# A change to a kernel

A Trainium2 kernel in raw Bass. Each change is traced through the code before it is run; then its result is given, and at the end why.

## The inputs

From the reference program:

~~~python
kernel_name = 'mk_seq_postln_d1_jaxref_r8_8e675a'
~~~

The reference program's inputs, by name, type and shape:

~~~text
L0_attn_x: float32 [4, 512, 256]
L0_attn_Wq: float32 [256, 256]
L0_attn_bq: float32 [256]
L0_attn_Wk: float32 [256, 256]
L0_attn_bk: float32 [256]
L0_attn_Wv: float32 [256, 256]
L0_attn_bv: float32 [256]
L0_attn_Wo: float32 [256, 256]
L0_attn_bo: float32 [256]
L0_ffn_w_gate: float32 [256, 8]
L0_ffn_w_gate_up: float32 [8, 256, 256]
L0_ffn_w_down: float32 [8, 128, 256]
L0_ffn_w_sh_gate_up: float32 [256, 1024]
L0_ffn_w_sh_down: float32 [512, 256]
~~~

## The kernel

This version passes the check below. Parts that the changes do not touch are left out, as marked.

~~~python
from contextlib import ExitStack
import numpy as np
import concourse.bass as bass
from concourse import mybir
F32 = mybir.dt.float32
F32R = mybir.dt.float32r
BF16 = mybir.dt.bfloat16
I32 = mybir.dt.int32
U32 = mybir.dt.uint32
ALU = mybir.AluOpType
ACT = mybir.ActivationFunctionType
AX = mybir.AxisListType
P = 128
NB, SEQ, D = 4, 512, 256
KD = D // P
NH, DH = 16, 16
HB = P // DH
NE, TOPK, IM, IS = 8, 2, 128, 512
CS = IS // P
TB = SEQ // P
T = NB * TB
TOK = NB * SEQ
NT = -(-((TOK * TOPK + NE * (P - 1)) // P) // 4) * 4
NSLOT = NT * P
EPS_ATT, EPS_LN = 1e-6, 1e-5
AW = KD * 2 * D + KD * D + KD * D
WKV, WQ, WO = 0, KD * 2 * D, KD * 2 * D + KD * D
# ... lines 28 to 35 left out
DT = D + TAG
FILLS = 5
TAG_LOADS = 4
UNIT = 2
RING = 4
WORDS = NT // RING + 1
WORD_TILES = RING + 2
NTW = (WORDS + 1) * RING
E_BITS = (NE - 1).bit_length()
# ... lines 45 to 48 left out
C_IOTA = C_EPS + TB
C_TRI = C_IOTA + NE
# ... lines 51 to 53 left out
NC_ = C_FILL + TAG
RSQRT_MAGIC = 0x5F3759DF
def build(nc, xT, x, watt, batt, bq, wffn, wgate, consts, out):
# ... lines 57 to 59 left out
    with ctx:
        def sb(name, shape, dt=F32):
            return ctx.enter_context(nc.sbuf_tensor(name, shape, dt))
        def sem(name):
            return ctx.enter_context(nc.semaphore(name))
        cst = sb("cst", [P, NC_])
        tri = sb("tri", [P, P], BF16)
        ones = sb("ones", [P, P], BF16)
        one_f = sb("one_f", [33, P], F32R)
        b_row = sb("b_row", [33, 3 * D], F32R)
        bq_sb = sb("bq_sb", [P, KD])
        wg_sb = sb("wg_sb", [P, KD, NE])
        wa_hi = sb("wa_hi", [P, AW], F32R)
        wa_lo = sb("wa_lo", [P, AW], F32R)
# ... lines 74 to 76 left out
        xt_raw = sb("xt_raw", [P, 2, KD, SEQ])
        xt_hi = sb("xt_hi", [P, 2, KD, SEQ], F32R)
        xt_lo = sb("xt_lo", [P, 2, KD, SEQ], F32R)
        x1 = sb("x1", [P, T, DT])
# ... lines 81 to 94 left out
        nw = sb("nw", [P, 2, 4, TB])
# ... lines 96 to 100 left out
        hot_m = sb("hot_m", [P, T * NE], BF16)
# ... lines 102 to 109 left out
        te_f = sb("te_f", [P, NTW])
        tag = sb("tag", [P, NT, TAG])
        dst_f = sb("dst_f", [P, NT])
        dst = sb("dst", [P, NT], U32)
        te_w = sb("te_w", [1, WORDS])
        te_i = sb("te_i", [1, WORDS], I32)
        b_raw = k_sb[0:33, 0:3, :].rearrange("p a d -> p (a d)")
# ... lines 117 to 134 left out
        ident = cst[:, C_ID:C_ID + P]
        blk = cst[:, C_BLK:C_BLK + P]
        headm = cst[:, C_HEAD:C_HEAD + HB]
        bank = [ctx.enter_context(nc.psum_tensor(f"bank{i}", [P, 512], F32)) for i in range(8)]
        lg_bank = bank[7][:, 0:TB * NE]
        def x1t_bank(b, m):
            return bank[(4, 6)[m]] if b == NB - 1 else bank[2 + m]
        names = """b_cleared cst_in bias_in small_in watt_in0 watt_in1 watt_in2 res_in0 res_in1 res_in2 res_in3
            xt_in0 xt_in1 stage_in0 stage_in1 zero_in
            bf_ready bias_ready ones_ready kvw_split qw_split ow_split wf_split wf_staged_free
            xhi_ready xlo_ready kv_mm kv_out q_mm q_out kvp_mm kvm_out num_mm o_out ot_mm ot_hi_out ot_lo_out
            y_mm r_out x1_out x1t_mm x1f_out x1hi_out x1lo_out lg_mm lg_out
# ... lines 147 to 153 stand in the diff
        ey_st = [sem(f"ey_st{u}") for u in range(RING)]
        pair_in = [sem(f"pair_in{n}") for n in range(T // UNIT)]
        tag_in = [sem(f"tag_in{n}") for n in range(TAG_LOADS)]
        xt_in = [S["xt_in0"], S["xt_in1"]]
        stage_in = [S["stage_in0"], S["stage_in1"]]
        def rstd(v, link, h, fused):
            va, y, t, m = (nw[:, h, n, :] for n in range(4))
            link(v.tensor_scalar(va, mv[:, h, :, 1], EPS_LN, None, ALU.add))
            link(v.tensor_scalar(y.bitcast(I32), va.bitcast(I32), -0.5, float(RSQRT_MAGIC), ALU.mult, ALU.add))
            for _ in range(3):
                if fused:
                    link(v.scalar_tensor_tensor(t, y, -0.5, y, ALU.mult, ALU.mult))
                    link(v.tensor_tensor(t, t, va, ALU.mult))
                    link(v.scalar_tensor_tensor(y, t, 1.5, y, ALU.add, ALU.mult))
                else:
                    link(v.tensor_tensor(t, y, y, ALU.mult))
                    link(v.tensor_tensor(t, t, va, ALU.mult))
                    link(v.tensor_scalar(t, t, -0.5, 1.5, ALU.mult, ALU.add))
                    link(v.tensor_tensor(y, t, y, ALU.mult))
            if fused:
                return v.scalar_tensor_tensor(m, mv[:, h, :, 0], -1.0, y, ALU.mult, ALU.mult)
            link(v.tensor_tensor(m, mv[:, h, :, 0], y, ALU.mult))
            return v.tensor_scalar(m, m, -1.0, None, ALU.mult)
        block = ctx.enter_context(nc.Block())
        @block.sync
        def _(sp):
            def load_xt(b):
                sp.dma_start(xt_raw[:, b % 2], xT[b].rearrange("p (k n) -> p k n", k=KD)).then_inc(xt_in[b % 2], 16)
# ... lines 182 to 185 left out
            sp.dma_start(wa_raw[:, WKV:WQ], watt[:, WKV:WQ]).then_inc(S["watt_in0"], 16)
            sp.dma_start(wa_raw[:, WQ:WO], watt[:, WQ:WO]).then_inc(S["watt_in1"], 16)
            load_xt(1)
            sp.dma_start(wa_raw[:, WO:AW], watt[:, WO:AW]).then_inc(S["watt_in2"], 16)
# ... lines 190 to 195 left out
            for i in range(NCH):
                if i < FILLS:
                    if i == 0:
                        sp.wait_ge(S["fill_made"], 1)
                    n = NT // FILLS
                    sp.dma_start(x_scat[i * n * P:(i + 1) * n * P, :].rearrange("(a p) d -> p a d", p=P),
                                 fill.unsqueeze(1).broadcast_to([P, n, DT])).then_inc(S["zero_in"], 16)
                if i == 6:
# ... lines 204 to 211 stand in the diff
                load_chunk(i)
            for b in range(NB):
                sp.wait_ge(S[f"scattered{b}"], 16 * TOPK * TB)
# ... lines 215 to 220 left out
            for n in range(TAG_LOADS):
                j = slice(n * NT // TAG_LOADS, (n + 1) * NT // TAG_LOADS)
                sp.dma_start(tag[:, j, :], x_scat.rearrange("(t p) d -> p t d", p=P)[:, j, D:DT]).then_inc(tag_in[n], 16)
            with sp.Fori(0, NT // RING - 1) as i:
                for v in range(RING):
                    load_tile(i * RING + (RING + v), v)
            for u in range(RING):
                sp.wait_ge(ey_st[u], 16 * (NT // RING))
            for n in range(T // UNIT):
                if n >= PAIRS:
                    sp.wait_ge(S["acc_out"], UNIT * (n - PAIRS + 1))
                rows = slice(2 * n * UNIT * P, 2 * (n + 1) * UNIT * P)
                sp.dma_start(pair[n % PAIRS].rearrange("p i j d -> p i (j d)"),
                             y_scat[rows, :].rearrange("(i p j) d -> p i (j d)", p=P, j=TOPK)).then_inc(pair_in[n], 16)
            for b in range(NB):
                sp.wait_ge(S["fin_out"], TB * (b + 1))
                sp.dma_start(out[b].rearrange("(t p) d -> p t d", p=P), x1[:, b * TB:(b + 1) * TB, 0:D]
                             ).then_inc(S["stored"], 16)
            sp.wait_ge(S["stored"], 16 * NB)
        @block.tensor
        def _(pe):
            mm = nc.tensor.matmul
            def split3(o, w_hi, w_lo, m_hi, m_lo, start, stop):
                mm(o, w_hi, m_hi, start=start, stop=False)
                mm(o, w_hi, m_lo, start=False, stop=False)
                return mm(o, w_lo, m_hi, start=False, stop=stop)
            def proj_kv(b, t):
                i = b * TB + t
                if t == 0:
                    pe.wait_ge(S["xhi_ready"], b + 1)
                    pe.wait_ge(S["xlo_ready"], b + 1)
# ... lines 252 to 272 stand in the diff
                        last = split3(o, wa_hi[:, w], wa_lo[:, w], xt_hi[:, b % 2, k, :], xt_lo[:, b % 2, k, :],
                                      k == 0, k == KD - 1)
                    last.then_inc(S["q_mm"], 1)
            def k_t_v(b):
                pe.wait_ge(S["kv_out"], TB * (b + 1))
                if b >= 1:
                    pe.wait_ge(S["ot_hi_out"], KD * (b - 1) + 1)
                    pe.wait_ge(S["ot_lo_out"], KD * (b - 1) + 1)
                for m in range(KD):
                    o = bank[4][:, m * (P + 1):(m + 1) * (P + 1)]
                    for t in range(TB):
                        last = mm(o, k_sb[:, t, m * P:(m + 1) * P], v_sb[:, t, m, :],
                                  start=(t == 0), stop=(t == TB - 1))
                last.then_inc(S["kvp_mm"], 1)
            def attend(b, ts):
                pe.wait_ge(S["kvm_out"], b + 1)
                pe.wait_ge(S["q_out"], KD * (b + 1))
                for t in ts:
# ... lines 291 to 295 left out
                    for m in range(KD):
                        last = mm(o[:, m * (P + HB):(m + 1) * (P + HB)], q_t[:, m, t * P:(t + 1) * P], kvm[:, m, :],
                                  start=True, stop=True)
                    last.then_inc(S["num_mm"], 1)
            def o_transposed(b):
                if b >= 1:
                    pe.wait_ge(S["ot_lo_out"], KD * b)
                if b >= 2:
                    pe.wait_ge(S["lg_out"], b - 1)
                for t in range(TB):
                    pe.wait_ge(S["o_out"], TB * b + t + 1)
                    for m in range(KD):
                        last = nc.tensor.transpose(bank[(4, 7)[m]][:, t * P:(t + 1) * P],
                                                   o_sb[:, t, m * P:(m + 1) * P], ident)
                last.then_inc(S["ot_mm"], 1)
            def proj_o(b):
                pe.wait_ge(S["ot_hi_out"], KD * (b + 1))
                pe.wait_ge(S["ot_lo_out"], KD * (b + 1))
                if b == 0:
                    pe.wait_ge(S["ow_split"], 2)
                for t in range(TB):
                    if t >= 2:
                        pe.wait_ge(S["r_out"], TB * b + t - 1)
                    o = bank[5 + t % 2][:, 0:D]
                    mm(o, one_f[:, :], b_row[:, 2 * D:3 * D], start=True, stop=False)
                    for k in range(KD):
                        c = slice(t * P, (t + 1) * P)
                        w = slice(WO + k * D, WO + (k + 1) * D)
                        last = split3(o, ot_hi[:, k, c], ot_lo[:, k, c], wa_hi[:, w], wa_lo[:, w], False, k == KD - 1)
# ... lines 325 to 332 stand in the diff
                                                   x1[:, b * TB + t, m * P:(m + 1) * P], ident)
                last.then_inc(S["x1t_mm"], 1)
            def router(b):
                pe.wait_ge(S["x1f_out"], KD * (b + 1))
                pe.wait_ge(S["ot_lo_out"], KD * min(b + 2, NB))
                if b >= 1:
                    pe.wait_ge(S["lg_out"], b)
                for t in range(TB):
                    for k in range(KD):
                        last = mm(lg_bank[:, t * NE:(t + 1) * NE], x1_t[:, k, t * P:(t + 1) * P], wg_sb[:, k, :],
                                  start=(k == 0), stop=(k == KD - 1))
# ... lines 344 to 372 stand in the diff
                for t in range(TB):
                    if b >= 1:
                        pe.wait_ge(S["sres_out"], TB * (b - 1) + 2 * (t // 2) + 2)
                    o = bank[5 + t // 2][:, (t % 2) * D:(t % 2 + 1) * D]
                    for c in range(CS):
                        w = slice(SH_DN + c * D, SH_DN + (c + 1) * D)
                        n = slice(t * P, (t + 1) * P)
# ... lines 380 to 391 stand in the diff
                more = b + 1 < NB
                k_t_v(b)
                if more:
                    proj_kv(b + 1, 0)
                    proj_kv(b + 1, 1)
                else:
                    pe.wait_ge(S["kv_out"], T)
                    pe.wait_ge(S["wf_split"], 2 * (EX // CHUNK))
                    shared_gu(0, 0)
                attend(b, range(0, 2))
# ... lines 402 to 429 stand in the diff
            for b in (1, 2):
                shared_gu(b, 2)
                shared_gu(b, 3)
                if b < 2:
                    shared_gu(b + 1, 0)
                    shared_gu(b + 1, 1)
                shared_dn(b)
            def e_transposed(j, u, rounds, first=False):
# ... lines 438 to 440 left out
                o = bank[(4, 7)[u % 2]]
                for k in range(KD):
                    last = nc.tensor.transpose(o[:, k * P:(k + 1) * P], xg[:, u, k * P:(k + 1) * P], ident)
                last.then_inc(S["xt_e_mm"], 1)
            def weights_of(q):
                word = pe.value_load(te_i[0:1, bass.ds(q, 1)], min_val=0, max_val=(1 << (E_BITS * WORD_TILES)) - 1)
                return [((word >> (E_BITS * n)) & (NE - 1)) * EX_W + EX for n in range(WORD_TILES)]
            def e_gate_up(j, u, w, first=False):
# ... lines 449 to 453 left out
                for k in range(KD):
                    at = w + k * 2 * IM
                    last = split3(o, xe_hi[:, u % 2, k, :], xe_lo[:, u % 2, k, :], wf_hi[:, bass.ds(at, 2 * IM)],
                                  wf_lo[:, bass.ds(at, 2 * IM)], k == 0, k == KD - 1)
                last.then_inc(S["egu_mm"], 1)
            def e_h_transposed(j, u, first=False):
# ... lines 460 to 462 left out
                nc.tensor.transpose(bank[2 + u % 2][:, 0:P], eh[:, u % 2, :], ident).then_inc(S["eht_mm"], 1)
            def e_down(j, u, w, first=False):
# ... lines 465 to 468 left out
                at = w + KD * 2 * IM
                split3(bank[5 + u % 2][:, 0:D], he_hi[:, u % 2, :], he_lo[:, u % 2, :], wf_hi[:, bass.ds(at, D)],
                       wf_lo[:, bass.ds(at, D)], True, True).then_inc(S["ey_mm"], 1)
# ... lines 472 to 486 left out
            for i in range(NT // RING - 1):
                at = weights_of(i + 1)
# ... lines 489 to 494 left out
            at = weights_of(WORDS - 1)
# ... lines 496 to 501 left out
            pe.wait_ge(S["ey_out"], NT)
# ... lines 503 to 506 left out
        def _(act):
            copy, activation = nc.scalar.copy, nc.scalar.activation
            chain = [0]
            def link(ins):
                chain[0] += 1
                ins.then_inc(S["act_chain"], 1)
                act.wait_ge(S["act_chain"], chain[0])
            act.wait_ge(S["b_cleared"], 1)
            act.dma_start(b_raw[0:1, :], batt).then_inc(S["bias_in"], 16)
            act.dma_start(b_raw[32:33, :], batt).then_inc(S["bias_in"], 16)
            act.dma_start(cst[:, :], consts).then_inc(S["cst_in"], 16)
            act.dma_start(bq_sb[:, :], bq).then_inc(S["small_in"], 16)
            act.dma_start(wg_sb[:, :, :], wgate).then_inc(S["small_in"], 16)
            def split_x_hi(b):
                act.wait_ge(xt_in[b % 2], 16 * (b // 2 + 1))
                if b >= 2:
                    act.wait_ge(S["q_mm"], KD * (b - 1))
                for k in range(KD):
                    last = copy(xt_hi[:, b % 2, k, :], xt_raw[:, b % 2, k, :])
                last.then_inc(S["xhi_ready"], 1)
            def kv_out(b, t):
                act.wait_ge(S["kv_mm"], b * TB + t + 1)
                if b >= 1 and t == 0:
                    act.wait_ge(S["kvp_mm"], b)
                o = bank[t % 2]
                activation(k_sb[:, t, :], o[:, 0:D], ACT.Relu, scale=cst[:, C_DEC + t:C_DEC + t + 1])
                copy(v_sb[:, t, :, 0:P], o[:, D:2 * D].rearrange("p (k n) -> p k n", k=KD)).then_inc(S["kv_out"], 1)
            def q_out(b):
                for m in range(KD):
# ... lines 536 to 538 left out
                    activation(q_t[:, m, :], bank[2 + m][:, :], ACT.Relu, bias=bq_sb[:, m:m + 1]).then_inc(S["q_out"], 1)
            def ot_hi_out(b):
                act.wait_ge(S["ot_mm"], b + 1)
                if b >= 1:
# ... lines 543 to 548 stand in the diff
                    act.wait_ge(S["zero_in"], 16 * FILLS)
                if b >= 1:
                    act.wait_ge(S["lg_mm"], b)
                    act.wait_ge(S["x1lo_out"], KD * b)
                for m in range(KD):
                    copy(x1_t[:, m, :], x1t_bank(b, m)[:, :]).then_inc(S["x1f_out"], 1)
                act.wait_ge(S["x1f_out"], KD * (b + 1))
                for m in range(KD):
                    copy(x1t_hi[:, b, m, :], x1_t[:, m, :]).then_inc(S["x1hi_out"], 1)
            def shared_sg(b, c):
                i = b * CS + c
                act.wait_ge(S["sgu_mm"], i + 1)
                if i >= 2:
                    act.wait_ge(S["sh_out"], i - 1)
                activation(sg[:, i % 2, :], bank[2 * (i % 2)][:, :], ACT.Silu).then_inc(S["sg_out"], 1)
# ... lines 564 to 569 left out
            split_x_hi(0)
# ... lines 571 to 573 left out
            split_x_hi(1)
            act.wait_ge(S["small_in"], 32)
            q_out(0)
            for b in range(NB - 1):
# ... lines 578 to 597 stand in the diff
            shared_hh(0, 3)
            shared_sg(1, 0)
            shared_sg(1, 1)
# ... lines 601 to 611 left out
            def e_x_hi(j, u, first=False):
# ... lines 613 to 615 left out
                copy(xe_hi[:, u % 2, :, :], bank[(4, 7)[u % 2]][:, 0:KD * P].rearrange("p (k n) -> p k n", k=KD)
                     ).then_inc(S["xe_hi_out"], 1)
            def e_silu(j, u, first=False):
# ... lines 619 to 621 left out
                activation(eg[:, u % 2, :], bank[u % 2][:, 0:IM], ACT.Silu).then_inc(S["eg_out"], 1)
            def e_h_hi(j, u, first=False):
# ... lines 624 to 626 left out
                copy(he_hi[:, u % 2, :], bank[2 + u % 2][:, 0:P]).then_inc(S["he_hi_out"], 1)
            def e_y(j, u, rounds):
# ... lines 629 to 631 left out
                copy(ey[:, u, :], bank[5 + u % 2][:, 0:D]).then_inc(S["ey_out"], 1)
            act.wait_ge(S["y_mm"], T)
            act.wait_ge(S["lg_mm"], NB)
            act.wait_ge(S["x1lo_out"], KD * NB)
# ... lines 636 to 651 left out
            with act.Fori(0, NT // RING - 2) as i:
# ... lines 653 to 658 left out
            for s in range(NT - 3, NT + 1):
                if s + 2 < NT:
                    e_x_hi(s + 2, (s + 2) % RING)
                if s + 1 < NT:
                    e_silu(s + 1, (s + 1) % RING)
                if s < NT:
                    e_h_hi(s, s % RING)
                e_y(s - 1, (s - 1) % RING, (s - 1) // RING)
            def apply_norm(b, t):
                act.wait_ge(S["ln_out"], b + 1)
                r = x1[:, b * TB + t, 0:D]
                activation(r, r, ACT.Identity, scale=nw[:, b % 2, 1, t:t + 1], bias=nw[:, b % 2, 3, t:t + 1]
                           ).then_inc(S["fin_out"], 1)
            for c in range(CS):
                shared_sg(3, c)
                shared_hh(3, c)
            for b in range(NB):
# ... lines 676 to 678 left out
        def _(dve):
            v = nc.vector
            chain = [0]
            def link(*instructions):
                for ins in instructions:
# ... lines 684 to 690 stand in the diff
            v.memset(b_raw[:, :], 0.0).then_inc(S["b_cleared"], 1)
            v.memset(v_sb[:, :, :, P:P + 1], 1.0)
            link(v.memset(one_f[:, :].bitcast(F32), 0.0))
            link(v.memset(one_f[0:1, :].bitcast(F32), 1.0))
            v.memset(one_f[32:33, :].bitcast(F32), 1.0).then_inc(S["ones_ready"], 1)
# ... lines 696 to 714 stand in the diff
                    dve.wait_ge(S["num_mm"], TB * b)
                for m in range(KD):
                    o = bank[4][:, m * (P + 1):(m + 1) * (P + 1)]
                    v.tensor_tensor(kvm[:, m, 0:P], o[:, 0:P], blk, ALU.mult)
                    last = v.tensor_scalar(kvm[:, m, P:P + HB], headm, o[:, P:P + 1], None, ALU.mult)
                last.then_inc(S["kvm_out"], 1)
            def o_out(b, t):
                dve.wait_ge(S["num_mm"], TB * b + t + 1)
                o = bank[5 + t % 2][:, 0:KD * (P + HB)].rearrange("p (k n) -> p k n", k=KD)
                zt = z[:, t % 2]
                link(v.tensor_scalar(zt, o[:, :, P:P + HB], cst[:, C_EPS + t:C_EPS + t + 1], None, ALU.add))
# ... lines 726 to 728 left out
                for m in range(KD):
                    last = v.tensor_tensor(
                        o_sb[:, t, m * P:(m + 1) * P].rearrange("p (h e) -> p h e", h=HB),
                        o[:, m, 0:P].rearrange("p (h e) -> p h e", h=HB),
                        zt[:, m, :].unsqueeze(2).broadcast_to([P, HB, DH]), ALU.mult)
                last.then_inc(S["o_out"], 1)
            def ot_lo_out(b):
                if b >= 1:
                    dve.wait_ge(S["y_mm"], TB * b)
                for m in range(KD):
                    dve.wait_ge(S["ot_hi_out"], KD * b + m + 1)
                    v.tensor_tensor(ot_lo[:, m, :], bank[(4, 7)[m]][:, :], ot_hi[:, m, :].bitcast(F32),
                                    ALU.subtract).then_inc(S["ot_lo_out"], 1)
            def r_out(b, t):
# ... lines 743 to 745 left out
                r = x1[:, b * TB + t, 0:D]
                v.tensor_tensor(r, bank[5 + t % 2][:, 0:D], r, ALU.add).then_inc(S["r_out"], 1)
                dve.wait_ge(S["r_out"], TB * b + t + 1)
                link(v.bn_stats(stat[:, t, :], r))
                return v.bn_aggr(mv[:, 0, t, :], stat[:, t, :])
            def moments(b):
# ... lines 752 to 764 stand in the diff
                v.tensor_copy(logit[:, ts, :], lg_bank.rearrange("p (t e) -> p t e", t=TB)
                              ).then_inc(S["lg_out"], 1)
                dve.wait_ge(S["lg_out"], b + 1)
                for t in range(b * TB, (b + 1) * TB):
                    link(v.max(top_v[:, t, :], logit[:, t, :]))
                    last = v.max_index(top_i[:, t, :], top_v[:, t, :], logit[:, t, :])
                link(last)
            def shared_h(b, c):
# ... lines 773 to 777 left out
                v.tensor_tensor(hf[:, i % 2, :], bank[2 * (i % 2) + 1][:, :], sg[:, i % 2, :], ALU.mult
                                ).then_inc(S["sh_out"], 1)
            def shared_lo(b, c):
                i = b * CS + c
                dve.wait_ge(S["shh_out"], i + 1)
                v.tensor_tensor(hh_lo[:, c, :], hf[:, i % 2, :], hh_hi[:, c, :].bitcast(F32), ALU.subtract
                                ).then_inc(S["shl_out"], 1)
            def shared_out(b):
                for t in range(TB):
                    if t % 2 == 0:
                        dve.wait_ge(S["sdn_mm"], 2 * b + t // 2 + 1)
                    r = x1[:, b * TB + t, 0:D]
                    if t == 0:
                        dve.wait_ge(S[f"scattered{b}"], 16 * TOPK * TB)
                    v.tensor_tensor(r, bank[5 + t // 2][:, (t % 2) * D:(t % 2 + 1) * D], r, ALU.add
                                    ).then_inc(S["sres_out"], 1)
            def route():
                link(v.tensor_copy(ix_f[:, :, :], top_i[:, :, 0:TOPK]))
                v.tensor_copy(x1[:, :, D], cst[:, C_TOK:C_TOK + T]).then_inc(S["tags_out"], 1)
                v.tensor_copy(x1[:, :, D + 1], ix_f[:, :, 0]).then_inc(S["tags_out"], 1)
                iota = cst[:, C_IOTA:C_IOTA + NE].unsqueeze(1).broadcast_to([P, T, NE])
                for j in range(TOPK):
                    link(v.tensor_tensor(hot[:, j, :].rearrange("p (t e) -> p t e", t=T), iota,
                                         ix_f[:, :, j:j + 1].broadcast_to([P, T, NE]), ALU.is_equal))
                v.tensor_tensor(hot_m[:, :], hot[:, 0, :], hot[:, 1, :], ALU.add).then_inc(S["hot_out"], 1)
                v.tensor_tensor(wtmp[:, 0, :], top_v[:, :, 1], top_v[:, :, 0], ALU.subtract).then_inc(S["tail_norm"], 1)
# ... lines 804 to 810 stand in the diff
                link(v.tensor_tensor_scan(c[:, 2, :], c[:, 1, :], c[:, 0, :], 0.0, ALU.mult, ALU.add))
                link(v.tensor_tensor(c[:, 3, :], c[:, 2, :], c[:, 0, :], ALU.subtract))
                link(v.tensor_scalar(c[:, 4, :], c[:, 3, :], float(P), None, ALU.mult))
                link(v.tensor_tensor(pos[:, :].rearrange("p (t e) -> p t e", t=T),
                                     bank[4][:, 0:T * NE].rearrange("p (t e) -> p t e", t=T),
                                     c[:, 4, :].unsqueeze(1).broadcast_to([P, T, NE]), ALU.add))
                for j in range(TOPK):
                    link(v.tensor_tensor(hot[:, j, :], hot[:, j, :], pos[:, :], ALU.mult))
                    link(v.tensor_reduce(slot_f[:, j, :], hot[:, j, :].rearrange("p (t e) -> p t e", t=T), AX.X, ALU.add))
                v.tensor_copy(slot[:, :, :], slot_f[:, :, :]).then_inc(S["slots_out"], 1)
                link(v.tensor_tensor(te_c[:, :, :], c[:, 2, :].unsqueeze(1).broadcast_to([P, NTW, NE]),
                                     cst[:, C_TILE:C_TILE + NTW].unsqueeze(2).broadcast_to([P, NTW, NE]), ALU.is_le))
                link(v.tensor_reduce(te_f[:, :], te_c[:, :, :], AX.X, ALU.add))
                link(v.tensor_scalar(te_f[:, :], te_f[:, :], float(NE - 1), None, ALU.min))
                def column(n):
                    return te_f[0:1, :].rearrange("p (q w) -> p q w", w=RING)[:, n // RING:n // RING + WORDS, n % RING]
                link(v.tensor_copy(te_w[:, :], column(WORD_TILES - 1)))
                for n in reversed(range(WORD_TILES - 1)):
                    dst = te_w if n else te_i
                    ins = v.scalar_tensor_tensor(dst[:, :], te_w[:, :], float(1 << E_BITS), column(n), ALU.mult, ALU.add)
                    if n:
                        link(ins)
                ins.then_inc(S["te_out"], 1)
                dve.wait_ge(S["exp_out"], 1)
                link(v.tensor_scalar(wtmp[:, 2, :], wtmp[:, 1, :], 1.0, None, ALU.add))
                link(v.reciprocal(w_top[:, 0, :], wtmp[:, 2, :]))
                link(v.tensor_tensor(w_top[:, 1, :], wtmp[:, 1, :], w_top[:, 0, :], ALU.mult))
            for b in range(NB - 1):
                kvm_out(b)
# ... lines 840 to 846 stand in the diff
                moments(b)
            b = NB - 1
            kvm_out(b)
# ... lines 850 to 856 stand in the diff
            top_two(b - 2)
            shared_h(0, 0)
# ... lines 859 to 865 stand in the diff
            shared_h(0, 2)
            top_two(b)
            route()
# ... lines 869 to 874 left out
            for b in (1, 2):
# ... lines 876 to 879 left out
                    shared_lo(b, c)
                shared_out(b - 1)
                if b < 2:
# ... lines 883 to 893 stand in the diff
                    dve.wait_ge(S["egu_mm"], j - 1)
                v.tensor_tensor(xe_lo[:, u % 2, :, :],
                                bank[(4, 7)[u % 2]][:, 0:KD * P].rearrange("p (k n) -> p k n", k=KD),
                                xe_hi[:, u % 2, :, :].bitcast(F32), ALU.subtract).then_inc(S["xe_lo_out"], 1)
            def e_h(j, u, first=False):
# ... lines 899 to 901 left out
                v.tensor_tensor(eh[:, u % 2, :], bank[u % 2][:, IM:2 * IM], eg[:, u % 2, :], ALU.mult
                                ).then_inc(S["eh_out"], 1)
            def e_h_lo(j, u, first=False):
# ... lines 905 to 907 left out
                v.tensor_tensor(he_lo[:, u % 2, :], bank[2 + u % 2][:, 0:P], he_hi[:, u % 2, :].bitcast(F32),
                                ALU.subtract).then_inc(S["he_lo_out"], 1)
# ... lines 910 to 913 left out
            e_h(1, 1, first=True)
            e_h_lo(0, 0, first=True)
# ... lines 916 to 921 stand in the diff
                    e_x_lo(s + 2, w)
                    e_h(s + 1, (w + 3) % RING)
                    e_h_lo(s, (w + 2) % RING)
            e_h(NT - 1, (NT - 1) % RING)
            for s in (NT - 2, NT - 1):
                e_h_lo(s, s % RING)
            def combine(n):
# ... lines 929 to 932 left out
                link(*(v.scalar_tensor_tensor(x1[:, i, 0:D], y[:, i % UNIT, 0, :], w_top[:, 0, i:i + 1],
                                              x1[:, i, 0:D], ALU.mult, ALU.add) for i in tiles))
                for i in tiles:
                    v.scalar_tensor_tensor(x1[:, i, 0:D], y[:, i % UNIT, 1, :], w_top[:, 1, i:i + 1],
                                           x1[:, i, 0:D], ALU.mult, ALU.add).then_inc(S["acc_out"], 1)
                for i in tiles:
                    dve.wait_ge(S["acc_out"], i + 1)
                    ins = v.bn_stats(stat[:, i % TB, :], x1[:, i, 0:D])
                    if i == tiles[-1]:
                        link(ins)
                    else:
                        ins.then_inc(S["stat_out"], 1)
                dve.wait_ge(S["stat_out"], n + 1)
                b = tiles[0] // TB
                if b >= 2:
                    dve.wait_ge(S["ln_out"], b - 1)
                for i in tiles:
                    v.bn_aggr(mv[:, b % 2, i % TB, :], stat[:, i % TB, :]).then_inc(S["bn_out"], 1)
# ... lines 951 to 955 left out
                    combine(next(units))
            for n in range(CS - 1, T // UNIT - UNIT):
                combine(next(units))
# ... lines 959 to 964 stand in the diff
            g.memset(fill[:, 0:D], 0.0).then_inc(S["pool_chain"], 1)
            pool.wait_ge(S["cst_in"], 16)
            g.tensor_copy(fill[:, D:DT], cst[:, C_FILL:C_FILL + TAG]).then_inc(S["pool_chain"], 1)
            pool.wait_ge(S["pool_chain"], 2)
            pool.sem_inc(S["fill_made"], 1)
            def split_x_lo(b):
                pool.wait_ge(S["xhi_ready"], b + 1)
                for k in range(KD):
                    last = g.tensor_tensor(xt_lo[:, b % 2, k, :], xt_raw[:, b % 2, k, :],
                                           xt_hi[:, b % 2, k, :].bitcast(F32), ALU.subtract)
                last.then_inc(S["xlo_ready"], 1)
            def split_chunk(i):
                pool.wait_ge(stage_in[i % 2], 16 * (i // 2 + 1))
                c = slice(i * CHUNK, (i + 1) * CHUNK)
                g.tensor_copy(wf_hi[:, c], stage[:, i % 2, :]).then_inc(S["wf_split"], 1)
                pool.wait_ge(S["wf_split"], 2 * i + 1)
                g.tensor_tensor(wf_lo[:, c], stage[:, i % 2, :], wf_hi[:, c].bitcast(F32), ALU.subtract
                                ).then_inc(S["wf_split"], 1)
            def x1_lo(b):
                pool.wait_ge(S["x1hi_out"], KD * (b + 1))
                for m in range(KD):
# ... lines 986 to 992 stand in the diff
                for n in range(per):
# ... lines 994 to 1003 stand in the diff
            pool.wait_ge(S["tags_out"], 2)
            pool.wait_ge(S["x1_out"], T)
            for t in range(T):
                for j in range(TOPK):
                    pool.indirect_dma_start(out=x_scat, out_offset=bass.IndirectOffsetOnAxis(ap=slot[:, j, t:t + 1], axis=0),
                                            in_=x1[:, t, :], in_offset=None).then_inc(S[f"scattered{t // TB}"], 16)
            def send(j, u):
                pool.wait_ge(S["ey_out"], j + 1)
# ... lines 1012 to 1026 stand in the diff
                rstd(g, link, b % 2, fused=False).then_inc(S["ln_out"], 1)
def constants():
    p = np.arange(P)
# ... lines 1030 to 1036 left out
    c[:, C_IOTA:C_IOTA + NE] = np.arange(NE)
    c[:, C_TRI:C_TRI + P] = p[:, None] < p[None, :]
    c[:, C_TILE:C_TILE + NTW] = np.arange(NTW) - (RING - 1)
    c[:, C_TOK:C_TOK + T] = 2 * (np.arange(T)[None, :] * P + p[:, None])
    c[:, C_FILL:C_FILL + TAG] = np.stack([2 * (TOK + p), -np.ones(P)], axis=1)
# ... lines 1042 to 1070 left out
~~~

## The check

Each version is built for the chip and then run in the instruction-level simulator with its race detector on. The run must end, and the outputs must be finite and agree with the reference within bounds. A version can fail by a data race, a semaphore race, a deadlock, NaN or inf, wrong values, a read of memory that it has not written, or a refusal by the build. The simulator fills memory that was never written with NaN and refuses most reads of bytes that still belong to an earlier tile.

## Change 1, to the kernel above

~~~diff
--- before.py
+++ after.py
@@ -147,7 +147,7 @@
             hot_out rank_mm slots_out exp_in exp_out te_out scattered0 scattered1 scattered2 scattered3
             sgu_mm sg_out sh_out shh_out shl_out sdn_mm sres_out
             xt_e_mm xe_hi_out xe_lo_out egu_mm eg_out eh_out eht_mm he_hi_out he_lo_out ey_mm ey_out
-            fill_made tags_out dst_out bn_out mom_out acc_out stat_out ln_out fin_out stored
+            fill_made tags_out dst_out bn_out mom_out nw_out acc_out stat_out ln_out fin_out stored
             dve_chain pool_chain act_chain tail_norm""".split()
         S = {n: sem(n) for n in names}
         xg_in = [sem(f"xg_in{u}") for u in range(RING)]
@@ -204,8 +204,8 @@
                     sp.wait_ge(S["ow_split"], 2)
                     load_res(2)
                     load_res(3)
-                if i in (5, 8):
-                    b = 2 if i == 5 else 3
+                if i in (2, 6):
+                    b = 2 if i == 2 else 3
                     sp.wait_ge(S["xhi_ready"], b - 1)
                     sp.wait_ge(S["xlo_ready"], b - 1)
                     load_xt(b)
@@ -252,21 +252,24 @@
                 if i >= 2:
                     pe.wait_ge(S["kv_out"], i - 1)
                 o = bank[t % 2][:, :]
-                mm(o, one_f[:, :], b_row[:, 0:2 * D], start=True, stop=False)
                 for k in range(KD):
+                    if i == 0:
+                        pe.wait_ge(S["kvw_split"], k + 1)
                     c = slice(t * P, (t + 1) * P)
                     w = slice(WKV + k * 2 * D, WKV + (k + 1) * 2 * D)
-                    last = split3(o, xt_hi[:, b % 2, k, c], xt_lo[:, b % 2, k, c], wa_hi[:, w], wa_lo[:, w],
-                                  False, k == KD - 1)
-                last.then_inc(S["kv_mm"], 1)
-            def proj_q(b, ms):
+                    split3(o, xt_hi[:, b % 2, k, c], xt_lo[:, b % 2, k, c], wa_hi[:, w], wa_lo[:, w], k == 0, False)
+                if i == 0:
+                    pe.wait_ge(S["ones_ready"], 2)
+                    pe.wait_ge(S["bias_ready"], 1)
+                mm(o, one_f[:, :], b_row[:, 0:2 * D], start=False, stop=True).then_inc(S["kv_mm"], 1)
+            def proj_q(b):
                 if b == 0:
                     pe.wait_ge(S["qw_split"], 2)
-                for m in ms:
+                for m in range(KD):
                     if b >= 1:
                         pe.wait_ge(S["q_out"], KD * (b - 1) + m + 1)
-                    if b >= 2:
-                        pe.wait_ge(S["x1f_out"], KD * (b - 2) + m + 1)
+                    if b >= 3:
+                        pe.wait_ge(S["x1f_out"], KD * (b - 3) + m + 1)
                     o = bank[2 + m][:, :]
                     for k in range(KD):
                         w = slice(WQ + k * D + m * P, WQ + k * D + (m + 1) * P)
@@ -325,8 +328,8 @@
                     last.then_inc(S["y_mm"], 1)
             def x1_transposed(b):
                 pe.wait_ge(S["x1_out"], TB * (b + 1))
-                if b < NB - 1:
-                    pe.wait_ge(S["q_out"], KD * (b + 2))
+                if b < NB - 2:
+                    pe.wait_ge(S["q_out"], KD * (b + 3))
                 for t in range(TB):
                     for m in range(KD):
                         last = nc.tensor.transpose(x1t_bank(b, m)[:, t * P:(t + 1) * P],
@@ -344,29 +347,27 @@
                 last.then_inc(S["lg_mm"], 1)
             def ranks():
                 pe.wait_ge(S["hot_out"], 1)
-                o = bank[4][:, 0:T * NE]
-                mm(o, tri[:, :], hot_m[:, :], start=True, stop=False, skip_group_check=True)
-                for s in range(1, T):
-                    mm(o[:, s * NE:], ones[:, :], hot_m[:, 0:(T - s) * NE], start=False, stop=(s == T - 1),
-                       skip_group_check=True)
-                for t in range(T):
-                    last = mm(bank[7][:, 0:NE], ones[:, :], hot_m[:, t * NE:(t + 1) * NE],
-                              start=(t == 0), stop=(t == T - 1))
+                o = bank[4][:, 0:(T + 1) * NE]
+                mm(o[:, 0:T * NE], tri[:, :], hot_m[:, :], start=True, stop=False, skip_group_check=True)
+                for s in range(1, T + 1):
+                    last = mm(o[:, s * NE:], ones[:, :], hot_m[:, 0:(T + 1 - s) * NE], start=False, stop=(s == T),
+                              skip_group_check=True)
                 last.then_inc(S["rank_mm"], 1)
-            def shared_gu(b, c):
+            def shared_gu(b, c, part=None):
                 i = b * CS + c
                 if c == 0:
                     pe.wait_ge(S["x1hi_out"], KD * (b + 1))
                     pe.wait_ge(S["x1lo_out"], KD * (b + 1))
                 if i >= 2:
                     pe.wait_ge(S["sh_out"], i - 1)
-                for g in range(2):
+                for g in range(2) if part is None else (part,):
                     o = bank[2 * (i % 2) + g][:, :]
                     for k in range(KD):
                         w = slice(SH_GU + k * 2 * IS + g * IS + c * P, SH_GU + k * 2 * IS + g * IS + (c + 1) * P)
                         last = split3(o, wf_hi[:, w], wf_lo[:, w], x1t_hi[:, b, k, :], x1t_lo[:, b, k, :],
                                       k == 0, k == KD - 1)
-                last.then_inc(S["sgu_mm"], 1)
+                if part != 0:
+                    last.then_inc(S["sgu_mm"], 1)
             def shared_dn(b):
                 pe.wait_ge(S["shh_out"], CS * (b + 1))
                 pe.wait_ge(S["shl_out"], CS * (b + 1))
@@ -380,12 +381,9 @@
                         last = split3(o, hh_hi[:, c, n], hh_lo[:, c, n], wf_hi[:, w], wf_lo[:, w], c == 0, c == CS - 1)
                     if t % 2:
                         last.then_inc(S["sdn_mm"], 1)
-            pe.wait_ge(S["ones_ready"], 2)
-            pe.wait_ge(S["bias_ready"], 2)
-            pe.wait_ge(S["kvw_split"], 2)
             for t in range(TB):
                 proj_kv(0, t)
-            proj_q(0, range(KD))
+            proj_q(0)
             pe.wait_ge(S["cst_in"], 16)
             pe.wait_ge(S["small_in"], 32)
             for b in range(NB):
@@ -402,28 +400,30 @@
                 if more:
                     proj_kv(b + 1, 2)
                     proj_kv(b + 1, 3)
-                if b >= 1:
+                else:
                     x1_transposed(b - 1)
                 attend(b, range(2, TB))
                 if more:
-                    proj_q(b + 1, [0])
-                else:
+                    proj_q(b + 1)
+                o_transposed(b)
+                if more and b >= 1:
+                    x1_transposed(b - 1)
+                if not more:
                     pe.wait_ge(S["x1f_out"], KD * (NB - 1))
                     shared_gu(0, 1)
-                o_transposed(b)
-                if more:
-                    proj_q(b + 1, [1])
                 proj_o(b)
                 if b >= 1:
                     router(b - 1)
             shared_gu(0, 2)
             x1_transposed(NB - 1)
-            shared_gu(0, 3)
+            shared_gu(0, 3, part=0)
             router(NB - 1)
-            shared_gu(1, 0)
+            shared_gu(0, 3, part=1)
+            shared_gu(1, 0, part=0)
             pe.wait_ge(S["lg_out"], NB)
-            pe.wait_ge(S["bf_ready"], 2)
+            pe.wait_ge(S["bf_ready"], 1)
             ranks()
+            shared_gu(1, 0, part=1)
             shared_gu(1, 1)
             pe.wait_ge(S["r_out"], T)
             shared_dn(0)
@@ -543,6 +543,12 @@
                     act.wait_ge(S["y_mm"], TB * b)
                 for m in range(KD):
                     copy(ot_hi[:, m, :], bank[(4, 7)[m]][:, :]).then_inc(S["ot_hi_out"], 1)
+            def x1_apply(b):
+                act.wait_ge(S["nw_out"], b + 1)
+                for t in range(TB):
+                    r = x1[:, b * TB + t, 0:D]
+                    activation(r, r, ACT.Identity, scale=nw[:, 0, 1, t:t + 1], bias=nw[:, 0, 3, t:t + 1]
+                               ).then_inc(S["x1_out"], 1)
             def x1f_out(b):
                 act.wait_ge(S["x1t_mm"], b + 1)
                 if b == 0:
@@ -578,20 +584,24 @@
                 for t in range(TB):
                     kv_out(b + 1, t)
                 if b >= 1:
-                    x1f_out(b - 1)
+                    x1_apply(b - 1)
+                if b + 2 < NB:
+                    split_x_hi(b + 2)
                 q_out(b + 1)
                 ot_hi_out(b)
-                if b + 2 < NB:
-                    split_x_hi(b + 2)
+                if b >= 1:
+                    x1f_out(b - 1)
             act.wait_ge(S["q_mm"], KD * NB)
             act.wait_ge(S["xlo_ready"], NB)
             shared_sg(0, 0)
+            x1_apply(NB - 2)
             x1f_out(NB - 2)
+            ot_hi_out(NB - 1)
             shared_sg(0, 1)
-            ot_hi_out(NB - 1)
             shared_hh(0, 0)
             shared_hh(0, 1)
             shared_sg(0, 2)
+            x1_apply(NB - 1)
             x1f_out(NB - 1)
             shared_hh(0, 2)
             shared_sg(0, 3)
@@ -684,7 +694,7 @@
                     chain[0] += 1
                     ins.then_inc(S["dve_chain"], 1)
                 dve.wait_ge(S["dve_chain"], chain[0])
-            def split_w(sem_in, at, n, hi_only=False):
+            def split_w(at, n):
                 raw = wa_raw[:, at:at + n]
                 link(v.tensor_copy(wa_hi[:, at:at + n], raw))
                 return v.tensor_tensor(wa_lo[:, at:at + n], raw, wa_hi[:, at:at + n].bitcast(F32), ALU.subtract)
@@ -696,19 +706,23 @@
             v.memset(ones[:, :], 1.0).then_inc(S["ones_ready"], 1)
             dve.wait_ge(S["watt_in0"], 16)
             for k in range(KD):
-                split_w(None, WKV + k * 2 * D, 2 * D).then_inc(S["kvw_split"], 1)
+                split_w(WKV + k * 2 * D, 2 * D).then_inc(S["kvw_split"], 1)
+            dve.wait_ge(S["xhi_ready"], 1)
+            for k in range(KD):
+                ins = v.tensor_tensor(xt_lo[:, 0, k, :], xt_raw[:, 0, k, :], xt_hi[:, 0, k, :].bitcast(F32), ALU.subtract)
+            ins.then_inc(S["xlo_ready"], 1)
             dve.wait_ge(S["bias_in"], 32)
             link(v.tensor_copy(b_row[:, :], b_raw[:, :]))
-            S_ = v.tensor_tensor(b_row[32:33, :], b_raw[32:33, :], b_row[32:33, :].bitcast(F32), ALU.subtract)
-            S_.then_inc(S["bias_ready"], 2)
+            v.tensor_tensor(b_row[32:33, :], b_raw[32:33, :], b_row[32:33, :].bitcast(F32), ALU.subtract
+                            ).then_inc(S["bias_ready"], 1)
             dve.wait_ge(S["watt_in1"], 16)
             for k in range(KD):
-                split_w(None, WQ + k * D, D).then_inc(S["qw_split"], 1)
+                split_w(WQ + k * D, D).then_inc(S["qw_split"], 1)
             dve.wait_ge(S["watt_in2"], 16)
             for k in range(KD):
-                split_w(None, WO + k * D, D).then_inc(S["ow_split"], 1)
+                split_w(WO + k * D, D).then_inc(S["ow_split"], 1)
             dve.wait_ge(S["cst_in"], 16)
-            v.tensor_copy(tri[:, :], cst[:, C_TRI:C_TRI + P]).then_inc(S["bf_ready"], 2)
+            v.tensor_copy(tri[:, :], cst[:, C_TRI:C_TRI + P]).then_inc(S["bf_ready"], 1)
             def kvm_out(b):
                 dve.wait_ge(S["kvp_mm"], b + 1)
                 if b >= 1:
@@ -752,13 +766,11 @@
                 for t in range(TB):
                     last = r_out(b, t)
                 last.then_inc(S["mom_out"], 1)
-            def x1_out(b):
+            def x1_norm(b):
                 dve.wait_ge(S["mom_out"], b + 1)
-                link(rstd(v, link, 0, fused=True))
-                for t in range(TB):
-                    r = x1[:, b * TB + t, 0:D]
-                    v.tensor_scalar(r, r, nw[:, 0, 1, t:t + 1], nw[:, 0, 3, t:t + 1], ALU.mult, ALU.add
-                                    ).then_inc(S["x1_out"], 1)
+                if b >= 1:
+                    dve.wait_ge(S["x1_out"], TB * b)
+                rstd(v, link, 0, fused=True).then_inc(S["nw_out"], 1)
             def top_two(b):
                 dve.wait_ge(S["lg_mm"], b + 1)
                 ts = slice(b * TB, (b + 1) * TB)
@@ -804,7 +816,7 @@
             def slots():
                 c, ct, ci = cnt, cnt_i, None
                 dve.wait_ge(S["rank_mm"], 1)
-                link(v.tensor_scalar(ct[:, 0, :], bank[7][:, 0:NE], float(P - 1), None, ALU.add))
+                link(v.tensor_scalar(ct[:, 0, :], bank[4][:, T * NE:(T + 1) * NE], float(P - 1), None, ALU.add))
                 link(v.tensor_scalar(ct[:, 1, :], ct[:, 0, :], P.bit_length() - 1, None, ALU.logical_shift_right))
                 link(v.tensor_copy(c[:, 0, :], ct[:, 1, :]))
                 link(v.memset(c[:, 1, :], 1.0))
@@ -840,7 +852,7 @@
                 for t in range(TB):
                     o_out(b, t)
                     if b >= 1 and t == 1:
-                        x1_out(b - 1)
+                        x1_norm(b - 1)
                 if b >= 2:
                     top_two(b - 2)
                 ot_lo_out(b)
@@ -850,7 +862,7 @@
             for t in range(TB):
                 o_out(b, t)
                 if t == 1:
-                    x1_out(b - 1)
+                    x1_norm(b - 1)
             dve.wait_ge(S["xhi_ready"], NB)
             dve.wait_ge(S["q_mm"], KD * NB)
             dve.wait_ge(S["xlo_ready"], NB)
@@ -859,7 +871,7 @@
             ot_lo_out(b)
             shared_h(0, 1)
             moments(b)
-            x1_out(b)
+            x1_norm(b)
             top_two(b - 1)
             shared_lo(0, 0)
             shared_lo(0, 1)
@@ -883,11 +895,6 @@
                     shared_h(b + 1, 0)
                     shared_h(b + 1, 1)
             shared_out(2)
-            for n in range(TAG_LOADS):
-                j = slice(n * NT // TAG_LOADS, (n + 1) * NT // TAG_LOADS)
-                dve.wait_ge(tag_in[n], 16)
-                link(v.tensor_tensor(dst_f[:, j], tag[:, j, 1], te_f[:, j.start + RING - 1:j.stop + RING - 1], ALU.not_equal))
-                v.tensor_tensor(dst[:, j], dst_f[:, j], tag[:, j, 0], ALU.add).then_inc(S["dst_out"], 1)
             def e_x_lo(j, u, first=False):
                 dve.wait_ge(S["xe_hi_out"], j + 1)
                 if not first:
@@ -916,6 +923,11 @@
             e_x_lo(3, 3)
             e_h(2, 2)
             e_h_lo(1, 1, first=True)
+            for n in range(TAG_LOADS):
+                j = slice(n * NT // TAG_LOADS, (n + 1) * NT // TAG_LOADS)
+                dve.wait_ge(tag_in[n], 16)
+                link(v.tensor_tensor(dst_f[:, j], tag[:, j, 1], te_f[:, j.start + RING - 1:j.stop + RING - 1], ALU.not_equal))
+                v.tensor_tensor(dst[:, j], dst_f[:, j], tag[:, j, 0], ALU.add).then_inc(S["dst_out"], 1)
             with dve.Fori(0, NT // RING - 1) as i:
                 for w in range(RING):
                     s = i * RING + (w + 2)
@@ -959,6 +971,10 @@
             shared_out(3)
             for n in units:
                 combine(n)
+            dve.wait_ge(S["bn_out"], T)
+            dve.wait_ge(S["fin_out"], TB * (NB - 2))
+            link(rstd(v, link, (NB - 1) % 2, fused=True))
+            v.sem_inc(S["ln_out"], 1)
         @block.gpsimd
         def _(pool):
             g = nc.gpsimd
@@ -986,7 +1002,6 @@
                     g.tensor_tensor(x1t_lo[:, b, m, :], x1_t[:, m, :], x1t_hi[:, b, m, :].bitcast(F32),
                                     ALU.subtract).then_inc(S["x1lo_out"], 1)
             per = -(-NCH // NB)
-            split_x_lo(0)
             split_x_lo(1)
             done = 0
             for b in range(NB):
@@ -994,10 +1009,10 @@
                     if done < NCH:
                         split_chunk(done)
                         done += 1
-                    if n == 1 and b >= 1:
+                    if n == 1 and b + 2 < NB:
+                        split_x_lo(b + 2)
+                    if n == 3 and b >= 1:
                         x1_lo(b - 1)
-                if b + 2 < NB:
-                    split_x_lo(b + 2)
             x1_lo(NB - 1)
             pool.wait_ge(S["zero_in"], 16 * FILLS)
             pool.wait_ge(S["slots_out"], 1)
@@ -1012,15 +1027,16 @@
                 pool.indirect_dma_start(out=y_scat, out_offset=bass.IndirectOffsetOnAxis(ap=dst[:, j:j + 1], axis=0),
                                         in_=ey[:, u, :], in_offset=None,
                                         bounds_check=2 * TOK - 1, oob_is_err=False).then_inc(ey_st[u], 16)
-            pool.wait_ge(S["dst_out"], TAG_LOADS)
             for j in range(NT):
+                if j % (NT // TAG_LOADS) == 0:
+                    pool.wait_ge(S["dst_out"], j // (NT // TAG_LOADS) + 1)
                 send(j, j % RING)
             chain = [2]
             def link(ins):
                 chain[0] += 1
                 ins.then_inc(S["pool_chain"], 1)
                 pool.wait_ge(S["pool_chain"], chain[0])
-            for b in range(NB):
+            for b in range(NB - 1):
                 pool.wait_ge(S["bn_out"], TB * (b + 1))
                 if b >= 2:
                     pool.wait_ge(S["fin_out"], TB * (b - 1))
~~~

### Trace

1. The diff in order.
 - Adds the name `nw_out`.
 - SP: `load_xt(2)` and `load_xt(3)` move to i = 2 and 6.
 - PE `proj_kv`: the bias matmul goes last, and the start waits move inside. `proj_q` covers all m.
 - PE `x1_transposed`: its guard becomes `q_out` ≥ KD*(b+3).
 - PE `ranks`: 17 column blocks in bank 4, bank 7 dropped.
 - PE `shared_gu`: may be split by `part`. The main loop is reordered.
 - ACT: `x1_apply` writes x1 and takes over `x1_out`; the loop is reordered.
 - DVE: `split_w` loses parameters; `xt_lo` slot 0 is made on DVE; `bias_ready` and `bf_ready` count 1; `x1_norm` replaces `x1_out`.
 - DVE: `slots` reads bank 4; the dst block moves after the first expert steps; the last `rstd` and one `ln_out` increment come to DVE.
 - Pool: `split_x_lo(0)` dropped, later splits and `x1_lo` moved, `dst_out` waited in parts, norm loop one batch shorter.

2. `ranks`. T = 16 and NE = 8, so `o` has 136 columns.
 - The tri matmul with start writes 0..127 and clears the written bits of the whole bank.
 - s = 1 writes columns 8..135 from hot columns 0..127. Columns 128..135 have clear bits, so they are overwritten; 8..127 accumulate.
 - s = 16 adds hot block 0 into 128..135. That block thus sums t = 15 down to 0, the totals formerly in bank 7.
 - The Trainium skill (PSUM page) gives exactly this overwrite-or-add rule. `slots` reads `[T*NE:(T+1)*NE]` after `rank_mm`. Values agree.

3. Could `proj_kv` start before its operands exist? For i = 0 it waits `kvw_split` ≥ k+1, then `ones_ready` ≥ 2 and `bias_ready` ≥ 1 before the bias matmul, which is last in the group. Later tiles follow on the same queue. start is at k = 0 and stop at the bias. Closed.

4. Banks 2 and 3. In loop b = 1, `proj_q(2)` precedes `x1_transposed(0)`, which waits `q_out` ≥ 6, all of `q_out(2)`.
 - At b = 2, `proj_q(3)` waits `x1f_out` ≥ m+1, the copies of batch 0. `x1_transposed(1)` waits `q_out` ≥ 8.
 - `x1_transposed(2)` has no `q_out` guard, but waits `x1_out` ≥ 12. ACT reaches `x1_apply(2)` only after `q_out(3)` and `x1f_out(1)`, which ends its bank reads with `act.wait_ge(S["x1f_out"], ...)`. Ordered.

5. Could the reordered loops block?
 - ACT at b = 1: `kv_out(2,*)`, `x1_apply(0)` waiting `nw_out` ≥ 1, `split_x_hi(3)`, `q_out(2)`, `ot_hi_out(1)`, `x1f_out(0)`. DVE gives `nw_out` 1 after `o_out(1,1)`, which needs `attend(1, 0..1)`, issued by PE before any wait on `x1_apply(0)`.
 - At b = 3, PE's `x1_transposed(2)` needs `x1_apply(2)`, hence `o_out(3,1)`, hence the first two attends, already issued.
 - `x1_norm(1)` waits `x1_out` ≥ 4 from `x1_apply(0)`, so nw half 0 is not overwritten while read.
 - At the tail, `shared_gu(1,0,part=0)` waits `sh_out` ≥ 3, given by `shared_h(0,2)`; that needs no result of a later PE instruction. No cycle appears.
 - `x1_lo(b - 1)` sits at `n == 3`, so it needs per ≥ 4; CHUNK and NCH are in left-out lines, so this stays open.

6. `xlo_ready` now has two producers: DVE for batch 0, Pool for batches 1 to 3. Pool's `split_x_lo(1)` waits `xhi_ready` ≥ 2 only. Could its increment meet PE's `xlo_ready` ≥ 1 before DVE's? ACT lines between `split_x_hi(0)` and `split_x_hi(1)` are left out. If they hold `kv_out(0, t)`, then `xhi_ready` = 2 follows PE's wait and the order holds. Undecided by what is printed.

7. dst. The moved block still waits `tag_in[n]` and raises `dst_out` after each quarter. Pool waits `dst_out` ≥ 1, 2, 3, 4 at j = 0, NT/4, NT/2 and 3NT/4, so each column of dst is written before its send reads it. The expert steps on DVE before that block need nothing from the sends. Closed.

8. `ln_out`, which also has two producers. Pool: `for b in range(NB - 1)` raises it for b = 0, 1, 2. DVE raises it for b = 3 by `v.sem_inc(S["ln_out"], 1)`. The consumer is `act.wait_ge(S["ln_out"], b + 1)` in `apply_norm`. For b = 2 it waits ≥ 3 and means Pool's third.
 - DVE, before its increment: `bn_out` ≥ 16, its own counter, and `fin_out` ≥ TB*(NB-2) = 8, that is `apply_norm(0)` and `(1)` done. These need `ln_out` ≥ 2, Pool's first two.
 - Pool at b = 2: `bn_out` ≥ 12 and `fin_out` ≥ 4, then the unfused `rstd` chain on nw half 0, then its increment.
 - `combine` for b = 3 waits `ln_out` ≥ b-1 = 2, again short of Pool's third.

9. Does anything else order DVE's increment after Pool's third? `fin_out` ≥ 8 comes from ACT batches 0 and 1, which do not depend on `ln_out` 3. DVE's link waits only `dve_chain`. So with the count at 2, Pool's b = 2 and DVE's b = 3 run side by side: nw half 0 on Pool, half 1 on DVE.
 - If DVE finishes first, `ln_out` becomes 3, ACT's wait for batch 2 passes, and `activation(... nw[:, 0, 1, ...])` reads while Pool is still writing half 0.
 - DVE's chain is shorter: 9 fused steps after the first two against Pool's longer unfused chain, though Pool may begin earlier.
 - Hence two unordered increments can each meet the wait for 3. Formerly all four came from Pool in order.

10. Half 1 of nw itself: `fin_out` ≥ 8 shows batch 1's reads finished, so DVE's write there is ordered after them. `link` waits before `sem_inc`, so that sequencer increment does follow the data. The buffer is safe; the count is not.

11. Forecast. Steps 2, 3, 4 and 7 close; the chunk count and step 6 rest on left-out lines. Step 8 rests on printed lines and stands on every schedule as an unordered pair of increments on one semaphore with a wait between their values. The race detector is expected to report it as a semaphore race; the data race on nw half 0 is its consequence.

Verdict before the run: it fails with a semaphore race (chance of passing: 7 in 100).

### Result

The version failed with a semaphore race.

~~~text
SemaphoreRace: DVE (I-4842) increments semaphore 182:ln_out from 3 to 4 and is not ordered after Activation (I-3927)'s wait for it >= 3, which can be met by Pool (I-5303) (incremented it to 3) and also by this update: on hardware the wait may pass after either.
~~~

## Trying a fix

Steps 8 and 9 found this: `ln_out` 3 to 4 is DVE's `v.sem_inc`, 2 to 3 is Pool's for b = 2, and the wait >= 3 is ACT's. DVE must signal only after Pool's third increment; waiting just before `sem_inc` supplies that and leaves its `rstd` free.

~~~diff
--- before.py
+++ after.py
@@ -975,4 +975,5 @@
             dve.wait_ge(S["fin_out"], TB * (NB - 2))
             link(rstd(v, link, (NB - 1) % 2, fused=True))
+            dve.wait_ge(S["ln_out"], NB - 1)
             v.sem_inc(S["ln_out"], 1)
         @block.gpsimd
~~~

DVE's increment now follows all three of Pool's, so ACT's wait for 3 can be met only by Pool's third. Pool's third needs `bn_out` 12 and `fin_out` 4, both independent of the new wait, so no cycle arises. What remains is a fault the first one hid; the second pair of producers, on `xlo_ready`, is likely ordered through left-out ACT lines, since its increments come much earlier in the run. Chance of passing: 91 in 100.

The patched version passed the check.

The run confirms that the added wait removes the race and brings no deadlock; the patched version was not run on a chip. It cures the fault, and DVE's `rstd` may still overlap Pool's norm of batch 2; only the last signal is held back. Before `rstd` the wait would lose that overlap. The forecast's "likely ordered through left-out ACT lines" was a guess, and an early increment is not thereby an ordered one.

## Why change 1 failed

For a wait for at least a count, an increment that it did not count is safe when ordered after the wait, or after the increments that the wait counted; ordered after neither, it races if the wait can also be met with it in place of one of those. The rule is the race detector's. In the first kernel all four increments of `ln_out` came from Pool, in its own order, so each later one followed those that a wait had counted.

A run on the chip could go wrong (not run): engines synchronise only through semaphores, as the Trainium skill (Trainium Architecture — The Big Picture) says, so with DVE first ACT could read `nw` half 0 while Pool still writes it.

The trace in hindsight. The forecast was right, and steps 8 and 9 decided it. One count is false: step 9 says "9 fused steps after the first two". The three rounds give 9, and the closing product makes 10; the unfused chain has 14 after the first two. The finding does not rest on it. Step 6's second producer of `xlo_ready` and step 5's need for per ≥ 4 rested on left-out lines. The patched version keeps both, so the check accepts them there. The consequence named in step 11, the race on `nw` half 0, is closed too, because DVE's increment can no longer stand in for Pool's third.

To carry over. When one of several increments of a counting semaphore moves to another engine, check for each wait below the final count that every increment which the wait does not count, moved or not, is ordered after that wait, or after the increments that it counts; otherwise, if the wait can also be met by it, it can stand in for an increment that the wait meant.
